# A change to a kernel

A Trainium2 kernel in raw Bass. Each change is traced through the code before it is run; then its result is given, and at the end why.

## The inputs

The reference program's inputs, by name, type and shape:

~~~text
x: float32 [8, 256, 128]
ctx_1024: float32 [8, 256, 128]
mask_BxSxS2_bf1: bool [8, 256, 256]
L0_attn_mem: float32 [64, 128]
L0_attn_wq: float32 [128, 128]
L0_attn_wk: float32 [128, 128]
L0_attn_wv: float32 [128, 128]
L0_attn_wo: float32 [128, 128]
L0_attn_w1: float32 [512, 128]
L0_attn_b1: float32 [512]
L0_attn_w2: float32 [128, 512]
L0_attn_b2: float32 [128]
L0_attn_lin1: float32 [128, 128]
L0_attn_lin2: float32 [128, 128]
L0_attn_alpha: float32 []
L0_attn_theta: float32 []
L0_xattn_wq: float32 [128, 128]
L0_xattn_bq: float32 [128]
L0_xattn_wk: float32 [128, 128]
L0_xattn_bk: float32 [128]
L0_xattn_wv: float32 [128, 128]
L0_xattn_bv: float32 [128]
L0_xattn_wo: float32 [128, 128]
L0_xattn_bo: float32 [128]
L0_ffn_router_w: float32 [8, 128]
L0_ffn_w1: float32 [8, 128, 512]
L0_ffn_w2: float32 [8, 512, 128]
L1_attn_W_Q: float32 [128, 128]
L1_attn_W_K: float32 [128, 128]
L1_attn_W_V: float32 [128, 128]
L1_xattn_igate_w: float32 [8, 384]
L1_xattn_igate_b: float32 [8]
L1_xattn_fgate_w: float32 [8, 384]
L1_xattn_fgate_b: float32 [8]
L1_xattn_out_w: float32 [128]
L1_ffn_gate_w: float32 [8, 128]
L1_ffn_gate_b: float32 [8]
L1_ffn_expert_w: float32 [8, 128, 128]
L1_ffn_expert_b: float32 [8, 128]
~~~

## The kernel

This version passes the check below. Parts that the changes do not touch are left out, as marked.

~~~python
from contextlib import ExitStack
import concourse.bass as bass
from concourse import mybir
F32 = mybir.dt.float32
BF16 = mybir.dt.bfloat16
U8 = mybir.dt.uint8
U32 = mybir.dt.uint32
ALU = mybir.AluOpType
ACT = mybir.ActivationFunctionType
AX = mybir.AxisListType
P = 128
B, S, D = 8, 256, 128
NB = 2
STEPS = B // NB
T = NB * S
NC = T // P
QC = S // P
M = 64
KW = M + S
HID = 512
FC = HID // P
H0, DH0 = 4, 32
WIN = 64
KB = P + WIN
H1, DH1 = 16, 8
# ... lines 26 to 29 left out
NEG = -float(2 ** 100)
TERMS = [(0, 0), (0, 1), (0, 2), (1, 0), (1, 1), (2, 0)]
class Signal:
    def __init__(self, sem, per=1, primed=0):
        self.sem, self.per, self.primed = sem, per, primed
    def at(self, step, n=None):
        return self.sem, step * self.per + (self.per if n is None else n) + self.primed
    def before(self, step):
        return self.sem, step * self.per + self.primed
    def prime(self, eng):
        eng.sem_inc(self.sem, self.primed)
# ... lines 41 to 43 left out
class Chain:
    def __init__(self, eng, links, step):
        self.eng, self.links, self.step, self.n = eng, links, step, 0
    def link(self, ins, apart=None):
        self.n += 1
        ins.then_inc(self.links.sem, 1)
        if apart:
            wait_apart(self.eng, apart, *self.links.at(self.step, self.n))
        else:
            self.eng.wait_ge(*self.links.at(self.step, self.n))
    def close(self):
        assert self.n == self.links.per, (self.links.sem, self.n)
def decoder_kernel(nc, a, out, parts_dram):
    with ExitStack() as ctx:
        def sb(name, shape, dt=F32, scope=ctx):
            return scope.enter_context(nc.sbuf_tensor(name, shape, dt))
        def signal(name, per=1, primed=0):
            return Signal(ctx.enter_context(nc.semaphore(name)), per, primed)
        bank = [ctx.enter_context(nc.psum_tensor(f"bank{i}", [P, 512], F32)) for i in range(8)]
        square = ["L0_attn_wqT", "L0_attn_wkT", "L0_attn_wvT", "L0_attn_woT", "L0_attn_lin1T", "L0_attn_lin2T",
# ... lines 64 to 66 left out
        w1T = sb("w1T", [P, HID])
        w2 = sb("w2", [P, HID])
        w2T = sb("w2T", [P, FC, P])
        w1T_new = sb("w1T_new", [P, HID])
        w2T_new = sb("w2T_new", [P, FC, P])
        b1 = sb("b1", [P, FC])
        b1_new = sb("b1_new", [P, FC])
        b2 = sb("b2", [P, 1])
        b2_new = sb("b2_new", [P, 1])
        b1_rows = sb("b1_rows", [P, HID])
# ... lines 77 to 79 left out
        moe_w2 = sb("moe_w2", [P, E, FC, P])
# ... lines 81 to 84 left out
        gates_w = sb("gates_w", [P, 3, 40])
# ... lines 86 to 91 left out
        ident = sb("ident", [P, P])
        ident_b = sb("ident_b", [P, P], BF16)
        ones = sb("ones", [P, P])
        ones_b = sb("ones_b", [P, P], BF16)
        before_b = sb("before_b", [P, P], BF16)
        future_b = sb("future_b", [P, P], BF16)
        past_b = sb("past_b", [P, P], BF16)
        window = sb("window", [P, KB])
        mem_mask = sb("mem_mask", [M, M])
        head_sel = sb("head_sel", [96, H1, P], BF16)
        row_sel = sb("row_sel", [96, P], BF16)
        iota_e = sb("iota_e", [P, E])
        minus_half = sb("minus_half", [P, 32])
        vT_all = sb("vT_all", [P, STEPS * T])
        hT = sb("hT", [P, FC, T + M])
# ... lines 107 to 122 stand in the diff
        exp_a = signal("exp_a", NU)
        norm_a = signal("norm_a", NU)
        pT_a = signal("pT_a", NU)
        pTa_copied = signal("pTa_copied", NU)
        pTb_copied = signal("pTb_copied", NU)
        pv_a = signal("pv_a", NU)
        oT_copied = signal("oT_copied", 2)
        swa_ready = signal("swa_ready", 2)
        vT_copied = signal("vT_copied", 2)
        zT_a = signal("zT_a", FC + 1)
        hT_a = signal("hT_a", 2 * FC)
        pred_a = signal("pred_a", 1)
# ... lines 135 to 152 stand in the diff
        q_stack = sb("q_stack", [P, H1 // 2, T], BF16)
        k_stack = sb("k_stack", [P, H1 // 2, 2, T], BF16)
        v_aug = sb("v_aug", [P, NC, H1, 32])
        neg_max = sb("neg_max", [96, S], BF16)
        seen = sb("seen", [P, E])
# ... lines 158 to 164 left out
        x_in_used = signal("x_in_used", primed=1)
        ctx_used = signal("ctx_used", primed=1)
        zT_b = signal("zT_b", FC)
        hT_b = signal("hT_b", FC)
# ... lines 169 to 193 left out
        XU = NB * H1
# ... lines 195 to 260 left out
        xin = sb("xin", [P, NB, KW], scope=scope_a)
        xtok = sb("xtok", [P, NC + 1, P], scope=scope_a)
        qT_mem = sb("qT_mem", [P, M], scope=scope_a)
        kpad = sb("kpad", [P, H0, NB, KW], scope=scope_a)
        stats = sb("stats", [P, 2, 16], scope=scope_a)
        oT = sb("oT", [P, T + M], scope=scope_a)
        vT_mem = sb("vT_mem", [P, M], scope=scope_a)
        eT = sb("eT", [P, T + M], scope=scope_a)
        etok = sb("etok", [P, NC + 1, P], scope=scope_a)
        grad1 = sb("grad1", [P, HID], scope=scope_a)
        grad2 = sb("grad2", [P, HID], scope=scope_a)
        dz_sum = sb("dz_sum", [P, HID], scope=scope_a)
        e_sum = sb("e_sum", [P, P], scope=scope_a)
        stage = ExitStack()
        qT = sb("qT", [P, T], scope=stage)
        vtok = sb("vtok", [P, NB, 3, P], scope=stage)
# ... lines 277 to 281 left out
        zt = sb("zt", [P, 2, HID], scope=stage)
        sg = sb("sg", [P, 2, HID], scope=stage)
        ht = sb("ht", [P, 2, HID], scope=stage)
        sl = sb("sl", [P, 2, HID], scope=stage)
        dz = sb("dz", [P, 2, HID], scope=stage)
# ... lines 287 to 331 left out
        mx = sb("mx", [P, QC, H1], scope=stage)
# ... lines 333 to 336 left out
        stage.close()
        stage = ExitStack()
        he = sb("he", [P, 2, FC, T], scope=stage)
        stage.close()
# ... lines 341 to 347 left out
        stage.close()
# ... lines 349 to 367 left out
        stage.close()
        stage = ExitStack()
        fb_row = sb("fb_row", [1, 1, E * P], scope=stage)
        fb_m = sb("fb_m", [1, E * P], BF16, scope=stage)
        stage.close()
        scope_b.close()
        block = ctx.enter_context(nc.Block())
# ... lines 375 to 380 stand in the diff
            (w1T[:], a["L0_attn_w1T"]), (w2[:], a["L0_attn_w2"]),
            (w2T[:], a["L0_attn_w2T"].rearrange("(k p) d -> p k d", p=P)),
            (b1[:], a["L0_attn_b1_cols"]),
            (b2[:], a["L0_attn_b2"].unsqueeze(1)),
            (b1_rows[:], a["L0_attn_b1"].partition_broadcast(P)),
            (rate[:, 0:1], a["L0_attn_alpha"].partition_broadcast(P)),
            (rate[:, 1:2], a["L0_attn_theta"].partition_broadcast(P)),
            (xtok[0:M, NC, :], a["L0_attn_mem"]),
            (xin[:, 0, 0:M], a["L0_attn_memT"]),
            (xin[:, 1, 0:M], a["L0_attn_memT"]),
        ]
        late_w = [
# ... lines 393 to 405 left out
            (gates_w[:, :, 0:8], a["L1_xattn_igate_wT"].rearrange("(j p) e -> p j e", p=P)),
            (gates_w[:, :, 32:40], a["L1_xattn_fgate_wT"].rearrange("(j p) e -> p j e", p=P)),
        ]
        late_loaded = signal("late_loaded")
        @block.sync
        def _(sp):
            out_saved.prime(sp)
# ... lines 413 to 421 stand in the diff
                sp.wait_ge(*x_in_used.before(i))
                sp.dma_start(xT_in[:], a["xT"][:, rows]).then_inc(b_x_loaded.sem, 16)
                sp.dma_start(x_in[:], a["x"].rearrange("b s d -> (b s) d")[rows, :].rearrange("(c p) d -> p c d", p=P)).then_inc(b_x_loaded.sem, 16)
                sp.wait_ge(*ctx_used.before(i))
                sp.dma_start(ctxT[:], a["ctxT"][:, rows]).then_inc(b_ctx_loaded.sem, 16)
                sp.dma_start(ctx_tok[:], a["ctx_1024"].rearrange("b s d -> (b s) d")[rows, :].rearrange("(c p) d -> p c d", p=P)).then_inc(b_ctx_loaded.sem, 16)
                sp.dma_start(mask_q[:], a["mask_BxSxS2_bf1"].rearrange("b q k -> (b q) k")[rows, :].rearrange("(c p) k -> p c k", p=P)).then_inc(b_ctx_loaded.sem, 16)
                sp.dma_start(mask_k[:], a["maskT"].rearrange("b k q -> (b k) q")[rows, :].rearrange("(c p) q -> p c q", p=P)).then_inc(b_ctx_loaded.sem, 16)
                for h in range(H2):
                    r = slice(DH2 * h, DH2 * h + DH2)
                    sp.dma_start(kpad2[r, h, :], a["ctxT"][r, rows]).then_inc(b_ctx_loaded.sem, 16)
                for n, (ready, parts, stacked) in enumerate([(k_parts_ready, k_parts, k_stacked), (q_parts_ready, q_parts, q_stacked)]):
                    sp.wait_ge(*ready.at(i))
                    sp.dma_start(parts_dram[n].rearrange("j d t -> d j t"), parts[:]).then_inc(parts_saved.sem, 16)
                    sp.wait_ge(*parts_saved.at(i, 16 * (n + 1)))
                    for s in range(2):
                        for r, term in enumerate(TERMS):
                            src = parts_dram[n, term[1 - n]].rearrange("(p s d) t -> s d p t", s=2, d=DH1)[s]
                            dst = slice(64 * s + DH1 * r, 64 * s + DH1 * (r + 1))
                            sp.dma_start(k_stack[dst, :, s, :] if n == 0 else q_stack[dst, :, :], src).then_inc(stacked.sem, 16)
                sp.wait_ge(*x_norm.at(i))
                sp.dma_start(out.rearrange("b s d -> (b s) d")[rows, :].rearrange("(c p) d -> p c d", p=P), Y[:]).then_inc(out_saved.sem, 16)
            sp.wait_ge(*out_saved.before(STEPS))
# ... lines 445 to 460 stand in the diff
            pool.iota(iota_e[:], pattern=[[1, E]], base=0, channel_multiplier=0, allow_small_or_imprecise_dtypes=True)
# ... lines 462 to 497 stand in the diff
                    else:
                        pool.wait_ge(*bias_summed.at(i, c))
                    if c == 0:
# ... lines 501 to 507 stand in the diff
                    pool.tensor_tensor(rstd[:], var_eps[:], minus_half[:, 0:NC], ALU.pow).then_inc(rstd_ready.sem, 1)
                wait_apart(pool, passed, *b_ctx_loaded.at(i))
                pool.tensor_scalar(add_q[:], mask_q[:], -1.0, -NEG, ALU.add, ALU.mult)
                pool.tensor_scalar(add_k[:], mask_k[:], -1.0, -NEG, ALU.add, ALU.mult).then_inc(masks_ready.sem, 1)
                rsqrt(1)
                pool.wait_ge(*kh_ready.at(i))
                pool_chain = Chain(pool, pool_b, i)
                pool_chain.link(pool.tensor_tensor(kr[:], kf[:], k_parts[:, 0, :], ALU.subtract), passed)
                pool_chain.link(pool.tensor_copy(k_parts[:, 1, :], kr[:]))
                pool.tensor_tensor(k_parts[:, 2, :], kr[:], k_parts[:, 1, :], ALU.subtract).then_inc(k_parts_ready.sem, 1)
# ... lines 518 to 524 left out
                pool.tensor_scalar(v2_aug[:, :, :, 0:DH2], ctx_tok[:].rearrange("p c (h d) -> p c h d", h=H2), float(DH2) ** -0.5, None, ALU.mult).then_inc(v2_ready.sem, 1)
                pool.wait_ge(*var2_ready.at(i))
                pool.tensor_tensor(hrs[:], hm[:, 2, :], minus_half[:, 0:NC * H2], ALU.pow).then_inc(rstd2_ready.sem, 1)
                rsqrt(5)
                rsqrt(6)
# ... lines 530 to 536 stand in the diff
            pe.matmul(bank[1][:, M:2 * M], w["L0_attn_wkT"][:], xin[:, 0, 0:M], start=True, stop=True).then_inc(mem_qk.sem, 1)
# ... lines 538 to 555 stand in the diff
                        pe.wait_ge(*max_a.at(i, u - 1))
                    for h in range(H0):
                        dst = s_banks(u)[h // 2]
                        col = (h % 2) * KB
                        if c is None:
                            last = pe.matmul(dst[0:M, col:col + M], qT_mem[:], kpad[:, h, 0, 0:M], start=True, stop=True)
                        else:
                            last = pe.matmul(dst[:, col:col + KB], qT[:, b * S + c * P:b * S + (c + 1) * P],
                                             kpad[:, h, b, c * P:c * P + KB], start=True, stop=True)
                    last.then_inc(scores_a.sem, 1)
                def transposes(u):
                    b, c = units[u]
                    if u == 0:
                        pe.wait_ge(*v_copied.at(i))
# ... lines 570 to 574 left out
                    for h in range(H0):
                        if c is None:
                            last = pe.transpose(bank[3][0:M, h * P:h * P + M], probs[0:M, s, h, 0:M], ident[0:M, 0:M])
                        else:
                            pe.transpose(bank[3][:, h * P:(h + 1) * P], probs[:, s, h, 0:P], ident[:])
                            last = pe.transpose(bank[4][0:WIN, h * P:(h + 1) * P], probs[:, s, h, P:KB], ident[:])
                    last.then_inc(pT_a.sem, 1)
                def outputs(u):
                    b, c = units[u]
# ... lines 584 to 586 left out
                    for h in range(H0):
                        r = slice(DH0 * h, DH0 * h + DH0)
                        if c is None:
                            last = pe.matmul(bank[1][r, 0:M], vtok[0:M, 0, 0, r], probsT_a[0:M, s, h * P:h * P + M], start=True, stop=True)
                        else:
                            dst = bank[7][r, (b * QC + c) * P:(b * QC + c + 1) * P]
                            pe.matmul(dst, vtok[:, b, c, r], probsT_a[:, s, h * P:(h + 1) * P], start=True, stop=False)
# ... lines 594 to 616 stand in the diff
                for k in range(FC):
                    last = pe.matmul(bank[4][:, 0:M], w2T[:, k, :], hT[:, k, T:T + M], start=(k == 0), stop=(k == FC - 1))
                last.then_inc(pred_a.sem, 1)
                pe.wait_ge(*e_ready.at(i))
                for c in range(NC):
                    pe.transpose(bank[7][:, c * P:(c + 1) * P], eT[:, c * P:(c + 1) * P], ident[:])
                pe.transpose(bank[1][0:M, 0:P], eT[:, T:T + M], ident[:]).then_inc(eT_tr.sem, 1)
                pe.wait_ge(*vT_copied.at(i))
                pe.wait_ge(*etok_copied.at(i))
                def z_and_dh(c):
                    n = P if c < NC else M
                    zb, db = zd_banks(c)
                    if c >= 2:
                        pe.wait_ge(*dz_ready.at(i, c - 1))
                    x_c = xin[:, c // QC, M + (c % QC) * P:M + (c % QC + 1) * P] if c < NC else xin[:, 0, 0:M]
                    pe.matmul(zb[0:n], x_c, w1T[:], start=True, stop=True)
# ... lines 633 to 638 stand in the diff
                    pe.matmul(bank[0][:], xtok[0:n, c, :], dz[0:n, s], start=(c == 0), stop=(c == NC))
                    pe.matmul(bank[3][:], etok[0:n, c, :], ht[0:n, s], start=(c == 0), stop=(c == NC)).then_inc(grads_ready.sem, 1)
                    if c + 2 <= NC:
                        z_and_dh(c + 2)
            pe.wait_ge(*grads_added.before(STEPS))
            pe.wait_ge(*bias_summed.before(STEPS))
            for k in range(FC):
                pe.matmul(bank[1][:, k:k + 1], dz_sum[:, k * P:(k + 1) * P], ones[:, 0:1], start=True, stop=True)
            pe.matmul(bank[1][:, FC:FC + 1], e_sum[:], ones[:, 0:1], start=True, stop=True)
            for k in range(FC):
                last = pe.transpose(bank[4][:, k * P:(k + 1) * P], grad2[:, k * P:(k + 1) * P], ident[:])
# ... lines 650 to 652 left out
            pe.wait_ge(late_loaded.sem, 16 * len(late_w))
            with pe.Fori(0, STEPS) as i:
                def x_transpose(n):
                    pe.wait_ge(*x_norm.at(i, n))
                    for c in range(NC):
                        last = pe.transpose(bank[7][:, c * P:(c + 1) * P], X[:, c, :], ident[:])
# ... lines 659 to 661 left out
                pe.wait_ge(*f_added.before(i))
                for k in range(FC):
                    pe.matmul(bank[4 + k][:], w1T_new[:, k * P:(k + 1) * P], xT_in[:], start=True, stop=True).then_inc(zT_b.sem, 1)
                for k in range(FC):
                    pe.wait_ge(*hT_b.at(i, k + 1))
                    last = pe.matmul(bank[2][:], w2T_new[:, k, :], hT[:, k, 0:T], start=(k == 0), stop=(k == FC - 1))
                last.then_inc(out_mem.sem, 1)
                pe.matmul(bank[3][:], w["L0_attn_lin1T"][:], vT_all[:, bass.ds(i * T, T)], start=True, stop=True).then_inc(lin1.sem, 1)
# ... lines 670 to 672 left out
                for c in range(NC):
                    last = pe.transpose(bank[5][:, c * P:(c + 1) * P], g1[:, c * P:(c + 1) * P], ident[:])
# ... lines 675 to 686 left out
                for b in range(NB):
                    for h in range(H1):
                        n = b * H1 + h
                        if h >= 4:
                            pe.wait_ge(*s_read.at(i, n - 3))
                        elif b > 0:
                            pe.wait_ge(*exp_ready.at(i, n - H1 + 13))
# ... lines 694 to 698 left out
                    pe.wait_ge(*s_read.at(i, (b + 1) * H1))
# ... lines 700 to 705 left out
                    def scores_T(h):
# ... lines 707 to 709 left out
                        for c in range(QC):
                            dst = bank[4 + h % 4][:, c * S:(c + 1) * S]
# ... lines 712 to 716 left out
                    def values(g):
                        pe.wait_ge(*exp_ready.at(i, b * H1 + 4 * g + 4))
# ... lines 719 to 753 left out
                def down(e):
                    pe.wait_ge(*he_ready.at(i, (e + 1) * FC))
# ... lines 756 to 810 left out
                for c in range(NC):
                    pe.transpose(bank[1][:, c * H2:(c + 1) * H2], ga[:, c * P:(c + 1) * P], ident[0:H2, 0:H2])
                for c in range(NC):
                    last = pe.transpose(bank[1][:, 32 + c * H2:32 + (c + 1) * H2], gm[:, c * P:(c + 1) * P], ident[0:H2, 0:H2])
# ... lines 815 to 817 left out
                def exponents(n):
# ... lines 819 to 822 left out
                    for lo, q0, width, c in ((0, b * S, S, 0), (S, b * S + P, P, 1)):
                        pe.matmul(eb[:, lo:lo + width], head_sel[:, h, :], neg_pm[:, q0:q0 + width], start=True, stop=False)
                        pe.matmul(eb[:, lo:lo + P], ident_b[:], past_b[:], start=False, stop=True)
# ... lines 826 to 842 left out
                for b in range(NB):
# ... lines 844 to 846 left out
                    for c in range(QC):
                        for g in range(2):
                            last = pe.transpose(bank[b][:, (c * 2 + g) * P:(c * 2 + g + 1) * P], o5[:, b, g, c * P:(c + 1) * P], ident[:])
# ... lines 850 to 855 left out
                for n in range(FU):
                    c, half = n // 2, n % 2
                    if n >= 4:
                        pe.wait_ge(*f_act.at(i, n - 3))
                    pe.matmul(bank[4 + n % 4][:], XT[:, c * P:(c + 1) * P], ffn_w[:, half * 512:(half + 1) * 512], start=True, stop=False)
# ... lines 861 to 899 stand in the diff
                chain = Chain(act, act_a, i)
                for c in range(NC + 1):
# ... lines 902 to 908 stand in the diff
            with act.Fori(0, STEPS) as i:
                def x_copy(n):
                    act.wait_ge(*x_tr.at(i, n))
                    act.copy(XT[:], bank[7][:]).then_inc(xt_ready.sem, 1)
                for k in range(FC):
                    act.wait_ge(*zT_b.at(i, k + 1))
                    act.activation(hT[:, k, 0:T], bank[4 + k][:], ACT.Silu, bias=b1_new[:, k:k + 1]).then_inc(hT_b.sem, 1)
# ... lines 916 to 920 left out
                act.activation(kf[:], bank[1][:], ACT.Identity, bias=x_bk[:, 0:1]).then_inc(kf_ready.sem, 1)
                act.wait_ge(*kf_ready.at(i))
                act.copy(k_parts[:, 0, :], kf[:]).then_inc(kh_ready.sem, 1)
                x_copy(1)
                for b in range(NB):
                    for h in range(H1):
                        n = b * H1 + h
# ... lines 928 to 932 left out
                    for half in range(2):
# ... lines 934 to 936 left out
                        act.copy(o_heads[:, 2 * half:2 * half + 2, :], bank[half][:].rearrange("p (g q) -> p g q", g=2)).then_inc(o_copied.sem, 1)
                act.wait_ge(*o_tok_tr.at(i))
                act.copy(o_T[:], bank[0][:]).then_inc(o_T_ready.sem, 1)
# ... lines 940 to 942 left out
                for n in range(E * FC):
                    e, k = n // FC, n % FC
# ... lines 945 to 947 left out
                    act.activation(he[:, e % 2, k, :], bank[4 + n % 4][:], ACT.Silu).then_inc(he_ready.sem, 1)
                x_copy(3)
                act.wait_ge(*qkv_c.at(i))
                act.copy(aq[:], bank[0][:]).then_inc(aq_ready.sem, 1)
                act.copy(av[:], bank[2][:].rearrange("p (c d) -> p c d", c=NC)).then_inc(aq_ready.sem, 1)
                scale = float(D) ** -0.5
                for b in range(NB):
                    act.wait_ge(*amax_ready.at(i, b + 1))
                    act.activation(ap[:, b, 0, :], bank[4 + b][:, 0:P], ACT.Exp, bias=ast[:, 1, 2 * b:2 * b + 1], scale=scale,
                                   accum_out=ast[:, 2, 2 * b:2 * b + 1])
                    act.activation(ap[:, b, 1:3, :], bank[4 + b][:, P:3 * P].rearrange("p (j k) -> p j k", j=2), ACT.Exp,
                                   bias=ast[:, 1, 2 * b + 1:2 * b + 2], scale=scale,
                                   accum_out=ast[:, 2, 2 * b + 1:2 * b + 2]).then_inc(aexp_ready.sem, 1)
                for b in range(NB):
                    act.wait_ge(*apT_ready.at(i, b + 1))
                    act.copy(apT[:, b, :], bank[6 + b][:, 0:3 * P]).then_inc(apT_copied.sem, 1)
# ... lines 964 to 967 left out
                act.activation(gl[:], cs[:], ACT.Ln, bias=1.0).then_inc(ln_ready.sem, 1)
                act.wait_ge(*cols_ready.at(i))
                act.copy(a_col[:], bank[1][:, 0:32].rearrange("p (c h) -> p c h", c=NC)).then_inc(cols_copied.sem, 1)
                act.activation(em_col[:], bank[1][:, 32:64].rearrange("p (c h) -> p c h", c=NC), ACT.Exp, scale=-1.0).then_inc(cols_copied.sem, 1)
                act.wait_ge(*cols_copied.at(i, 1))
                for n in range(MU):
# ... lines 974 to 977 left out
                    act.activation(decay[:, n % 2, 0:S], bank[4 + n % 2][:, 0:S], ACT.Exp, bias=a_col[:, b * QC, h:h + 1])
                    act.activation(decay[:, n % 2, S:S + P], bank[4 + n % 2][:, S:S + P], ACT.Exp, bias=a_col[:, b * QC + 1, h:h + 1]).then_inc(decay_ready.sem, 1)
                for b in range(NB):
                    act.wait_ge(*pv2_ready.at(i, 2 * b + 2))
                    act.copy(o5[:, b], bank[2 + b][:].rearrange("p (g q) -> p g q", g=2)).then_inc(o5_copied.sem, 1)
# ... lines 983 to 986 left out
                    act.wait_ge(*f_ready.at(i, n + 1))
                    if n >= 2:
                        act.wait_ge(*f_added.at(i, n - 1))
                    act.activation(gl_act[:, n % 2], bank[4 + n % 4][:], ACT.Gelu).then_inc(f_act.sem, 1)
        @block.vector
# ... lines 992 to 998 stand in the diff
                for b in range(NB):
                    last = dve.tensor_copy(kpad[r, h, b, 0:M], bank[1][r, M:2 * M])
            last.then_inc(mem_k_done.sem, 1)
# ... lines 1002 to 1011 stand in the diff
                    if u >= 2:
                        dve.wait_ge(*pT_a.at(i, u - 1))
                    wait_apart(dve, passed, *scores_a.at(i, u + 1))
                    mask = mem_mask if c is None else window
                    for h in range(H0):
                        src = s_banks(u)[h // 2][0:n, (h % 2) * KB:(h % 2) * KB + keys]
                        last = dve.tensor_tensor_reduce(probs[0:n, s, h, 0:keys], src, mask[0:n, 0:keys], 1.0, NEG,
# ... lines 1019 to 1038 stand in the diff
                dve.wait_ge(*pred_a.at(i))
# ... lines 1040 to 1058 stand in the diff
                chain.close()
            dve.tensor_scalar(rate[:, 2:3], rate[:, 0:1], -1.0, 1.0, ALU.mult, ALU.add)
            dve.tensor_scalar(rate[:, 3:4], rate[:, 1:2], -1.0, None, ALU.mult).then_inc(upd_dve.sem, 1)
            dve.wait_ge(upd_dve.sem, 1)
            dve.wait_ge(*upd_pe.at(0))
            pairs = [(w1T_new[:], w1T[:], grad1[:]),
                     (w2T_new[:].rearrange("p k d -> p (k d)"), w2T[:].rearrange("p k d -> p (k d)"), bank[4][:]),
                     (b1_new[:], b1[:], bank[1][:, 0:FC]), (b2_new[:], b2[:], bank[1][:, FC:FC + 1])]
# ... lines 1067 to 1073 left out
            dve.wait_ge(late_loaded.sem, 16 * len(late_w))
            pro = Chain(dve, dve_pro, 0)
            pro.link(dve.tensor_copy(fb_parts[0:1, :], ffn_b[:]))
            pro.link(dve.tensor_tensor(fb_row[:, 0], ffn_b[:], fb_parts[0:1, :], ALU.subtract))
            pro.link(dve.tensor_copy(fb_m[:], fb_row[:, 0]))
            dve.tensor_copy(fb_parts[32:33, :], fb_m[:])
            dve.tensor_tensor(fb_parts[64:65, :], fb_row[:, 0], fb_m[:], ALU.subtract).then_inc(fb_ready.sem, 1)
            with dve.Fori(0, STEPS) as i:
                chain = Chain(dve, dve_b, i)
                def layernorm(n, dst):
# ... lines 1084 to 1091 left out
                    for c in range(NC):
                        last = dve.tensor_scalar(dst[:, c, :], R[:, c, :], mv[:, c, 0:1], rstd[:, c:c + 1], ALU.subtract, ALU.mult)
# ... lines 1094 to 1097 left out
                dve.scalar_tensor_tensor(g1[:], g1[:], 1.0, vT_all[:, bass.ds(i * T, T)], ALU.add, ALU.mult)
# ... lines 1099 to 1107 left out
                dve.tensor_tensor(v_aug[:, :, :, 0:DH1], bank[2][:].rearrange("p (c h d) -> p c h d", c=NC, h=H1),
                                  x_bv_rows[:].rearrange("p (h d) -> p h d", h=H1).unsqueeze(1).to_broadcast([P, NC, H1, DH1]), ALU.add).then_inc(v_aug_ready.sem, 1)
# ... lines 1110 to 1114 left out
                dve.tensor_tensor(q_parts[:, 2, :], qr[:], q_parts[:, 1, :], ALU.subtract).then_inc(q_parts_ready.sem, 1)
                dve.wait_ge(*masks_ready.at(i))
                for b in range(NB):
                    if b > 0:
                        dve.wait_ge(*mx_tr.at(i, b))
                    for h in range(H1):
                        wait_apart(dve, passed, *s_ready.at(i, b * H1 + h + 1))
# ... lines 1122 to 1132 left out
                    dve.tensor_tensor(neg_max[64:64 + H1, :], neg_r[:], neg_m[:], ALU.subtract).then_inc(neg_max_ready.sem, 1)
# ... lines 1134 to 1153 left out
                dve.tensor_tensor(share[:, 0, :], top[:, :, 1], top[:, :, 0], ALU.subtract).then_inc(share_diff.sem, 1)
# ... lines 1155 to 1217 left out
                dve.tensor_tensor(neg_pm[64:72, :], gi[:], pb2[:], ALU.subtract).then_inc(neg_pm_ready.sem, 1)
# ... lines 1219 to 1226 left out
                for b in range(NB):
                    src = bank[b][:].rearrange("p (c h j) -> p c h j", c=QC, h=H2)
# ... lines 1229 to 1234 left out
                for b in range(NB):
                    src = bank[b][:].rearrange("p (c h j) -> p c h j", c=QC, h=H2)
# ... lines 1237 to 1287 left out
                dve.wait_ge(*out_saved.before(i))
# ... lines 1289 to 1298 left out
def kernel(**inputs):
# ... lines 1300 to 1320 left out
    parts_dram = nc.dram_tensor("parts_dram", (2, 3, D, T), _mybir.dt.bfloat16, kind="Internal").ap()
# ... lines 1322 to 1324 left out
~~~

## The check

Each version is built for the chip and then run in the instruction-level simulator with its race detector on. The run must end, and the outputs must be finite and agree with the reference within bounds. A version can fail by a data race, a semaphore race, a deadlock, NaN or inf, wrong values, a read of memory that it has not written, or a refusal by the build. The simulator fills memory that was never written with NaN and refuses most reads of bytes that still belong to an earlier tile.

## Change 1, to the kernel above

~~~diff
--- before.py
+++ after.py
@@ -107,16 +107,21 @@
         load_w = signal("load_w", 16)
         passed = signal("passed")
         const_ready = signal("const_ready")
-        pool_zero = signal("pool_zero", 14)
+        zeros_made = signal("zeros_made", 6)
+        masks_made = signal("masks_made", 11)
+        sums_zero = signal("sums_zero")
         dve_pro = signal("dve_pro", 3)
-        x_loaded = signal("x_loaded", 32)
+        xin_loaded = signal("xin_loaded", 16)
+        xtok_loaded = signal("xtok_loaded", 16)
         mem_qk = signal("mem_qk")
         mem_q_done = signal("mem_q_done")
         mem_k_done = signal("mem_k_done")
-        qkv_ready = signal("qkv_ready")
+        qk_ready = signal("qk_ready")
+        v_ready = signal("v_ready")
         q_copied = signal("q_copied", 1)
         v_copied = signal("v_copied", 6)
-        k_copied = signal("k_copied", H0)
+        k_copied = signal("k_copied", 2)
+        k_copied_too = signal("k_copied_too", 2)
         NU = NB * QC + 1
         scores_a = signal("scores_a", NU)
         max_a = signal("max_a", NU)
@@ -135,18 +140,15 @@
         e_ready = signal("e_ready", 1)
         eT_tr = signal("eT_tr", 1)
         etok_copied = signal("etok_copied", 2)
-        zd_ready = signal("zd_ready", NC + 1)
+        zd_ready = signal("zd_ready", NC + 1, primed=1)
         z_biased = signal("z_biased", NC + 1)
         sg_ready = signal("sg_ready", NC + 1)
-        h_ready = signal("h_ready", NC + 1)
-        slope_ready = signal("slope_ready", NC + 1)
         dz_ready = signal("dz_ready", NC + 1)
         bias_summed = signal("bias_summed", NC + 1, primed=1)
         grads_ready = signal("grads_ready", NC + 1, primed=1)
         grads_added = signal("grads_added", 1, primed=1)
-        dve_a = signal("dve_a", 2 * NU + 1)
+        dve_a = signal("dve_a", 2 * NU + 1 + 3 * (NC + 1))
         act_a = signal("act_a", NC + 1)
-        pool_a = signal("pool_a", 2 * (NC + 1))
         upd_pe = signal("upd_pe")
         upd_dve = signal("upd_dve")
         updated = signal("updated")
@@ -375,6 +377,8 @@
         units = [(b, c) for b in range(NB) for c in range(QC)] + [(0, None)]
         def s_banks(u):
             return (bank[5], bank[6]) if u % 2 == 0 else (bank[0], bank[2])
+        v_banks = (bank[4], bank[7])
+        mlp_banks = (bank[5], bank[6], bank[3], bank[4])
         def zd_banks(c):
             return (bank[5], bank[6]) if c % 2 == 0 else (bank[4], bank[2])
         loads_w = [(w[n][:], a[n]) for n in square] + [
@@ -413,9 +417,10 @@
             for dst, src in loads_w:
                 sp.dma_start(dst, src).then_inc(load_w.sem, 16)
             with sp.Fori(0, STEPS) as i:
+                sp.wait_ge(*zd_ready.before(i))
+                sp.dma_start(xin[:, :, M:KW], a["xT"][:, bass.ds(i * T, T)].rearrange("d (b t) -> d b t", b=NB)).then_inc(xin_loaded.sem, 16)
                 sp.wait_ge(*grads_ready.before(i))
-                sp.dma_start(xin[:, :, M:KW], a["xT"][:, bass.ds(i * T, T)].rearrange("d (b t) -> d b t", b=NB)).then_inc(x_loaded.sem, 16)
-                sp.dma_start(xtok[:, 0:NC, :], a["x"].rearrange("b s d -> (b s) d")[bass.ds(i * T, T), :].rearrange("(c p) d -> p c d", p=P)).then_inc(x_loaded.sem, 16)
+                sp.dma_start(xtok[:, 0:NC, :], a["x"].rearrange("b s d -> (b s) d")[bass.ds(i * T, T), :].rearrange("(c p) d -> p c d", p=P)).then_inc(xtok_loaded.sem, 16)
             sp.wait_ge(*updated.at(0))
             with sp.Fori(0, STEPS) as i:
                 rows = bass.ds(i * T, T)
@@ -445,16 +450,23 @@
         @block.gpsimd
         def _(pool):
             bias_summed.prime(pool)
-            for t in (ones, dz_sum, e_sum, grad1, grad2):
-                pool.memset(t[:], 1.0 if t is ones else 0.0)
-            pool.memset(gates_w[:], 0.0)
-            pool.memset(kpad[:], 0.0)
+            def select(made, tile, op, fill, base, pattern, channel):
+                made.link(pool.affine_select(out=tile, in_=tile, compare_op=op, fill=fill, base=base,
+                                             pattern=pattern, channel_multiplier=channel))
+            made = Chain(pool, zeros_made, 0)
+            made.link(pool.memset(kpad[:], 0.0))
             pool.memset(ident[:], 0.0)
+            pool.memset(window[:], 0.0)
+            made.link(pool.memset(mem_mask[:], 0.0))
+            select(made, ident[:], ALU.not_equal, 1.0, 0, [[-1, P]], 1)
+            select(made, mem_mask[:], ALU.is_ge, NEG, 0, [[-1, M]], 1)
+            select(made, window[:], ALU.is_gt, NEG, 0, [[1, KB]], -1)
+            select(made, window[:], ALU.is_ge, NEG, WIN, [[-1, KB]], 1)
+            made.close()
+            pool.memset(ones[:], 1.0).then_inc(const_ready.sem, 1)
             pool.memset(future_b[:], 0.0)
             pool.memset(past_b[:], 0.0)
             pool.memset(before_b[:], 1.0)
-            pool.memset(window[:], 0.0)
-            pool.memset(mem_mask[:], 0.0)
             pool.memset(head_sel[:], 0.0)
             pool.memset(row_sel[:], 0.0)
             pool.memset(minus_half[:], -0.5)
@@ -462,36 +474,23 @@
             for t in (q_stack, k_stack, neg_max, neg_pm, kpad2, v_aug, v2_aug, seen, fb_parts):
                 pool.memset(t[:], 0.0)
             pool.memset(ones8[:], 1.0)
-            made = Chain(pool, pool_zero, 0)
+            made = Chain(pool, masks_made, 0)
             made.link(pool.memset(ones_b[:], 1.0))
             pool.memset(v_aug[:, :, :, DH1:DH1 + 1], 1.0)
             pool.memset(v2_aug[:, :, :, DH2:DH2 + 1], float(DH2) ** -0.5)
-            for dst, src in late_w:
-                pool.dma_start(dst, src).then_inc(late_loaded.sem, 16)
-            def select(tile, op, fill, base, pattern, channel):
-                made.link(pool.affine_select(out=tile, in_=tile, compare_op=op, fill=fill, base=base,
-                                             pattern=pattern, channel_multiplier=channel))
-            select(ident[:], ALU.not_equal, 1.0, 0, [[-1, P]], 1)
-            select(future_b[:], ALU.is_ge, NEG, 0, [[-1, P]], 1)
-            select(past_b[:], ALU.is_ge, NEG, 0, [[1, P]], -1)
-            select(before_b[:], ALU.is_gt, 0.0, 0, [[1, P]], -1)
-            select(mem_mask[:], ALU.is_ge, NEG, 0, [[-1, M]], 1)
-            select(window[:], ALU.is_gt, NEG, 0, [[1, KB]], -1)
-            select(window[:], ALU.is_ge, NEG, WIN, [[-1, KB]], 1)
+            select(made, future_b[:], ALU.is_ge, NEG, 0, [[-1, P]], 1)
+            select(made, past_b[:], ALU.is_ge, NEG, 0, [[1, P]], -1)
+            select(made, before_b[:], ALU.is_gt, 0.0, 0, [[1, P]], -1)
             for part in range(3):
                 rows = slice(32 * part, 32 * part + H1)
-                select(head_sel[rows], ALU.not_equal, 1.0, 0, [[-1, H1], [0, P]], 1)
-                select(row_sel[32 * part:32 * part + 1], ALU.not_equal, 1.0, 0, [[0, P]], 1)
+                select(made, head_sel[rows], ALU.not_equal, 1.0, 0, [[-1, H1], [0, P]], 1)
+                select(made, row_sel[32 * part:32 * part + 1], ALU.not_equal, 1.0, 0, [[0, P]], 1)
+            made.link(pool.tensor_copy(ident_b[:], ident[:]))
             made.close()
-            pool.tensor_copy(ident_b[:], ident[:]).then_inc(const_ready.sem, 1)
+            pool.wait_ge(*sums_zero.at(0))
             with pool.Fori(0, STEPS) as i:
-                chain = Chain(pool, pool_a, i)
                 for c in range(NC + 1):
                     n, s = (P if c < NC else M), c % 2
-                    pool.wait_ge(*h_ready.at(i, c + 1))
-                    chain.link(pool.tensor_tensor(sl[0:n, s], sg[0:n, s], ht[0:n, s], ALU.mult))
-                    chain.link(pool.tensor_tensor(sl[0:n, s], sg[0:n, s], sl[0:n, s], ALU.subtract))
-                    pool.tensor_tensor(sl[0:n, s], sl[0:n, s], ht[0:n, s], ALU.add).then_inc(slope_ready.sem, 1)
                     pool.wait_ge(*dz_ready.at(i, c + 1))
                     if c == 0:
                         pool.wait_ge(*etok_copied.at(i))
@@ -501,7 +500,6 @@
                         pool.wait_ge(*bias_summed.before(i))
                     pool.tensor_tensor(e_sum[0:n], e_sum[0:n], etok[0:n, c, :], ALU.add)
                     pool.tensor_tensor(dz_sum[0:n], dz_sum[0:n], dz[0:n, s], ALU.add).then_inc(bias_summed.sem, 1)
-                chain.close()
             with pool.Fori(0, STEPS) as i:
                 def rsqrt(n):
                     pool.wait_ge(*var_ready.at(i, n))
@@ -530,7 +528,8 @@
                 pool_chain.close()
         @block.tensor
         def _(pe):
-            grads_ready.prime(pe)
+            for primed in (grads_ready, zd_ready):
+                primed.prime(pe)
             pe.wait_ge(load_w.sem, 16 * len(loads_w))
             pe.wait_ge(*const_ready.at(0))
             pe.matmul(bank[1][:, 0:M], w["L0_attn_wqT"][:], xin[:, 0, 0:M], start=True, stop=True)
@@ -538,18 +537,17 @@
             pe.wait_ge(*mem_q_done.at(0))
             pe.wait_ge(*mem_k_done.at(0))
             with pe.Fori(0, STEPS) as i:
-                pe.wait_ge(*x_loaded.at(i))
-                pe.wait_ge(*grads_added.before(i))
-                pe.wait_ge(*bias_summed.before(i))
-                pe.matmul(bank[0][:], w["L0_attn_wqT"][:], xin[:, :, M:KW], start=True, stop=True)
-                pe.matmul(bank[2][:], w["L0_attn_wkT"][:], xin[:, :, M:KW], start=True, stop=True)
+                pe.wait_ge(*xin_loaded.at(i))
+                pe.matmul(bank[5][:], w["L0_attn_wqT"][:], xin[:, :, M:KW], start=True, stop=True)
+                pe.matmul(bank[6][:], w["L0_attn_wkT"][:], xin[:, :, M:KW], start=True, stop=True).then_inc(qk_ready.sem, 1)
                 for b in range(NB):
                     for j, (k0, n) in enumerate([(0, P), (P, P), (2 * P, M)]):
-                        last = pe.matmul(bank[3 + b][0:n, j * P:(j + 1) * P], xin[:, b, k0:k0 + n],
+                        last = pe.matmul(v_banks[b][0:n, j * P:(j + 1) * P], xin[:, b, k0:k0 + n],
                                          w["L0_attn_wvT"][:], start=True, stop=True)
-                last.then_inc(qkv_ready.sem, 1)
+                last.then_inc(v_ready.sem, 1)
                 pe.wait_ge(*q_copied.at(i))
                 pe.wait_ge(*k_copied.at(i))
+                pe.wait_ge(*k_copied_too.at(i))
                 def scores(u):
                     b, c = units[u]
                     if u >= 2:
@@ -594,23 +592,23 @@
                             last = pe.matmul(dst, vtok[0:WIN, b, c + 1, r], probsT_b[:, s, h * P:(h + 1) * P], start=False, stop=True)
                     last.then_inc(pv_a.sem, 1)
                 scores(0)
+                pe.wait_ge(*grads_added.before(i))
+                pe.wait_ge(*bias_summed.before(i))
                 scores(1)
                 for u in range(NU):
                     transposes(u)
                     if u + 2 < NU:
                         scores(u + 2)
                     outputs(u)
-                pe.wait_ge(*oT_copied.at(i))
                 pe.wait_ge(*max_a.at(i))
-                pe.matmul(bank[0][:], w["L0_attn_woT"][:], oT[:, 0:T], start=True, stop=True).then_inc(swa_ready.sem, 1)
-                pe.matmul(bank[2][:, 0:M], w["L0_attn_woT"][:], oT[:, T:T + M], start=True, stop=True).then_inc(swa_ready.sem, 1)
                 for k in range(FC):
-                    if k >= 2:
-                        pe.wait_ge(*hT_a.at(i, k - 1))
-                    pe.matmul(bank[5 + k % 2][:], w1T[:, k * P:(k + 1) * P], xin[:, :, M:KW], start=True, stop=True).then_inc(zT_a.sem, 1)
+                    pe.matmul(mlp_banks[k][:], w1T[:, k * P:(k + 1) * P], xin[:, :, M:KW], start=True, stop=True).then_inc(zT_a.sem, 1)
                 for k in range(FC):
                     last = pe.matmul(bank[1][:, M * (k + 1):M * (k + 2)], w1T[:, k * P:(k + 1) * P], xin[:, 0, 0:M], start=True, stop=True)
                 last.then_inc(zT_a.sem, 1)
+                pe.wait_ge(*oT_copied.at(i))
+                pe.matmul(bank[0][:], w["L0_attn_woT"][:], oT[:, 0:T], start=True, stop=True).then_inc(swa_ready.sem, 1)
+                pe.matmul(bank[2][:, 0:M], w["L0_attn_woT"][:], oT[:, T:T + M], start=True, stop=True).then_inc(swa_ready.sem, 1)
                 pe.wait_ge(*hT_a.at(i))
                 for k in range(FC):
                     pe.matmul(bank[3][:], w2T[:, k, :], hT[:, k, 0:T], start=(k == 0), stop=(k == FC - 1))
@@ -633,6 +631,7 @@
                     pe.matmul(db[0:n], eT[:, c * P:c * P + n], w2[:], start=True, stop=True).then_inc(zd_ready.sem, 1)
                 z_and_dh(0)
                 z_and_dh(1)
+                pe.wait_ge(*xtok_loaded.at(i))
                 for c in range(NC + 1):
                     n, s = (P if c < NC else M), c % 2
                     pe.wait_ge(*dz_ready.at(i, c + 1))
@@ -861,39 +860,52 @@
                     pe.matmul(bank[4 + n % 4][:], row_sel[:], fb_parts[:, half * 512:(half + 1) * 512], start=False, stop=True).then_inc(f_ready.sem, 1)
         @block.scalar
         def _(act):
+            act.wait_ge(*sums_zero.at(0))
+            for dst, src in late_w:
+                act.dma_start(dst, src).then_inc(late_loaded.sem, 16)
             act.wait_ge(*mem_qk.at(0))
             act.copy(qT_mem[:], bank[1][:, 0:M]).then_inc(mem_q_done.sem, 1)
             with act.Fori(0, STEPS) as i:
-                act.wait_ge(*qkv_ready.at(i))
-                act.copy(qT[:], bank[0][:]).then_inc(q_copied.sem, 1)
+                act.wait_ge(*qk_ready.at(i))
+                act.copy(qT[:], bank[5][:]).then_inc(q_copied.sem, 1)
+                for h in range(2, H0):
+                    r = slice(DH0 * h, DH0 * h + DH0)
+                    act.copy(kpad[r, h, :, M:KW], bank[6][r].rearrange("p (b t) -> p b t", b=NB)).then_inc(k_copied_too.sem, 1)
+                act.wait_ge(*v_ready.at(i))
                 for b in range(NB):
                     for j, n in enumerate([P, P, M]):
-                        act.copy(vtok[0:n, b, j, :], bank[3 + b][0:n, j * P:(j + 1) * P]).then_inc(v_copied.sem, 1)
-                for u, (b, c) in enumerate(units):
-                    n, keys, s = (M, M, u % 2) if c is None else (P, KB, u % 2)
+                        act.copy(vtok[0:n, b, j, :], v_banks[b][0:n, j * P:(j + 1) * P]).then_inc(v_copied.sem, 1)
+                def exponentials(u):
+                    n, keys, s = (M, M, u % 2) if units[u][1] is None else (P, KB, u % 2)
                     act.wait_ge(*max_a.at(i, u + 1))
                     for h in range(H0):
                         last = act.activation(probs[0:n, s, h, 0:keys], probs[0:n, s, h, 0:keys], ACT.Exp,
                                               bias=stats[0:n, s, 4 + h:5 + h], scale=float(DH0) ** -0.5,
                                               accum_out=stats[0:n, s, 8 + h:9 + h])
                     last.then_inc(exp_a.sem, 1)
+                exponentials(0)
+                exponentials(1)
+                for u, (b, c) in enumerate(units):
+                    s = u % 2
                     act.wait_ge(*pT_a.at(i, u + 1))
                     if c is None:
                         act.copy(probsT_a[0:M, s].rearrange("p (h q) -> p h q", h=H0)[:, :, 0:M],
                                  bank[3][0:M].rearrange("p (h q) -> p h q", h=H0)[:, :, 0:M]).then_inc(pTa_copied.sem, 1)
                     else:
                         act.copy(probsT_a[:, s], bank[3][:]).then_inc(pTa_copied.sem, 1)
+                    if u + 2 < NU:
+                        exponentials(u + 2)
                 act.wait_ge(*pv_a.at(i))
                 act.copy(oT[:, 0:T], bank[7][:]).then_inc(oT_copied.sem, 1)
                 act.copy(oT[:, T:T + M], bank[1][:, 0:M]).then_inc(oT_copied.sem, 1)
-                act.wait_ge(*swa_ready.at(i))
-                act.copy(vT_mem[:], bank[2][:, 0:M]).then_inc(vT_copied.sem, 1)
                 for k in range(FC):
                     act.wait_ge(*zT_a.at(i, k + 1))
-                    act.activation(hT[:, k, 0:T], bank[5 + k % 2][:], ACT.Silu, bias=b1[:, k:k + 1]).then_inc(hT_a.sem, 1)
+                    act.activation(hT[:, k, 0:T], mlp_banks[k][:], ACT.Silu, bias=b1[:, k:k + 1]).then_inc(hT_a.sem, 1)
                 act.wait_ge(*zT_a.at(i))
                 for k in range(FC):
                     act.activation(hT[:, k, T:T + M], bank[1][:, M * (k + 1):M * (k + 2)], ACT.Silu, bias=b1[:, k:k + 1]).then_inc(hT_a.sem, 1)
+                act.wait_ge(*swa_ready.at(i))
+                act.copy(vT_mem[:], bank[2][:, 0:M]).then_inc(vT_copied.sem, 1)
                 act.wait_ge(*eT_tr.at(i))
                 act.copy(etok[:, 0:NC, :], bank[7][:].rearrange("p (c d) -> p c d", c=NC)).then_inc(etok_copied.sem, 1)
                 act.copy(etok[0:M, NC, :], bank[1][0:M, 0:P]).then_inc(etok_copied.sem, 1)
@@ -902,7 +914,7 @@
                     n, s = (P if c < NC else M), c % 2
                     act.wait_ge(*z_biased.at(i, c + 1))
                     if c >= 2:
-                        act.wait_ge(*slope_ready.at(i, c - 1))
+                        act.wait_ge(*dz_ready.at(i, c - 1))
                     chain.link(act.activation(sg[0:n, s], zt[0:n, s], ACT.Tanh, scale=0.5))
                     act.activation(sg[0:n, s], sg[0:n, s], ACT.Copy, scale=0.5, bias=0.5).then_inc(sg_ready.sem, 1)
                 chain.close()
@@ -992,7 +1004,10 @@
         def _(dve):
             for primed in (grads_added, f_added, x_in_used, ctx_used):
                 primed.prime(dve)
-            dve.wait_ge(*pool_zero.at(0, 1))
+            for t in (gates_w, dz_sum, e_sum, grad1, grad2):
+                last = dve.memset(t[:], 0.0)
+            last.then_inc(sums_zero.sem, 1)
+            dve.wait_ge(*zeros_made.at(0, 1))
             dve.wait_ge(*mem_q_done.at(0))
             for h in range(H0):
                 r = slice(DH0 * h, DH0 * h + DH0)
@@ -1002,10 +1017,10 @@
             dve.wait_ge(*const_ready.at(0))
             with dve.Fori(0, STEPS) as i:
                 chain = Chain(dve, dve_a, i)
-                dve.wait_ge(*qkv_ready.at(i))
-                for h in range(H0):
+                dve.wait_ge(*qk_ready.at(i))
+                for h in range(2):
                     r = slice(DH0 * h, DH0 * h + DH0)
-                    dve.tensor_copy(kpad[r, h, :, M:KW], bank[2][r].rearrange("p (b t) -> p b t", b=NB)).then_inc(k_copied.sem, 1)
+                    dve.tensor_copy(kpad[r, h, :, M:KW], bank[6][r].rearrange("p (b t) -> p b t", b=NB)).then_inc(k_copied.sem, 1)
                 def maxima(u):
                     b, c = units[u]
                     n, keys, s = (M, M, u % 2) if c is None else (P, KB, u % 2)
@@ -1019,20 +1034,26 @@
                                                         ALU.add, ALU.max, stats[0:n, s, h:h + 1])
                     chain.link(last)
                     dve.tensor_scalar(stats[0:n, s, 4:8], stats[0:n, s, 0:4], -float(DH0) ** -0.5, None, ALU.mult).then_inc(max_a.sem, 1)
-                maxima(0)
-                for u, (b, c) in enumerate(units):
-                    n, keys, s = (M, M, u % 2) if c is None else (P, KB, u % 2)
-                    if u + 1 < NU:
-                        maxima(u + 1)
+                def normalise(u):
+                    n, keys, s = (M, M, u % 2) if units[u][1] is None else (P, KB, u % 2)
                     dve.wait_ge(*exp_a.at(i, u + 1))
                     chain.link(dve.reciprocal(stats[0:n, s, 12:16], stats[0:n, s, 8:12]))
                     dve.tensor_tensor(probs[0:n, s, :, 0:keys], probs[0:n, s, :, 0:keys],
                                       stats[0:n, s, 12:16].unsqueeze(2).to_broadcast([n, H0, keys]), ALU.mult).then_inc(norm_a.sem, 1)
+                maxima(0)
+                maxima(1)
+                normalise(0)
+                for u, (b, c) in enumerate(units):
+                    s = u % 2
                     dve.wait_ge(*pT_a.at(i, u + 1))
                     if c is None:
                         dve.memset(probsT_b[:, s, 0:1], 0.0).then_inc(pTb_copied.sem, 1)
                     else:
                         dve.tensor_copy(probsT_b[:, s], bank[4][0:WIN]).then_inc(pTb_copied.sem, 1)
+                    if u + 2 < NU:
+                        maxima(u + 2)
+                    if u + 1 < NU:
+                        normalise(u + 1)
                 dve.wait_ge(*swa_ready.at(i, 1))
                 dve.tensor_copy(vT_all[:, bass.ds(i * T, T)], bank[0][:]).then_inc(vT_copied.sem, 1)
                 dve.wait_ge(*vT_copied.at(i))
@@ -1040,19 +1061,23 @@
                 dve.scalar_tensor_tensor(eT[:, 0:T], bank[3][:], b2[:, 0:1], vT_all[:, bass.ds(i * T, T)], ALU.add, ALU.subtract)
                 chain.link(dve.scalar_tensor_tensor(eT[:, T:T + M], bank[4][:, 0:M], b2[:, 0:1], vT_mem[:], ALU.add, ALU.subtract))
                 dve.tensor_scalar(eT[:, T:T + M], eT[:, T:T + M], float(NB), None, ALU.mult).then_inc(e_ready.sem, 1)
+                def biased(c):
+                    n, s = (P if c < NC else M), c % 2
+                    dve.wait_ge(*zd_ready.at(i, c + 1))
+                    dve.tensor_tensor(zt[0:n, s], zd_banks(c)[0][0:n], b1_rows[0:n], ALU.add).then_inc(z_biased.sem, 1)
+                biased(0)
                 for c in range(NC + 1):
                     n, s = (P if c < NC else M), c % 2
-                    zb, db = zd_banks(c)
-                    dve.wait_ge(*zd_ready.at(i, c + 1))
+                    if c < NC:
+                        biased(c + 1)
+                    dve.wait_ge(*sg_ready.at(i, c + 1))
                     if c >= 2:
                         dve.wait_ge(*grads_ready.at(i, c - 1))
-                        dve.wait_ge(*slope_ready.at(i, c - 1))
                         dve.wait_ge(*bias_summed.at(i, c - 1))
-                    dve.tensor_tensor(zt[0:n, s], zb[0:n], b1_rows[0:n], ALU.add).then_inc(z_biased.sem, 1)
-                    dve.wait_ge(*sg_ready.at(i, c + 1))
-                    dve.tensor_tensor(ht[0:n, s], zt[0:n, s], sg[0:n, s], ALU.mult).then_inc(h_ready.sem, 1)
-                    dve.wait_ge(*slope_ready.at(i, c + 1))
-                    dve.tensor_tensor(dz[0:n, s], db[0:n], sl[0:n, s], ALU.mult).then_inc(dz_ready.sem, 1)
+                    chain.link(dve.tensor_tensor(ht[0:n, s], zt[0:n, s], sg[0:n, s], ALU.mult))
+                    chain.link(dve.scalar_tensor_tensor(sl[0:n, s], sg[0:n, s], -1.0, ht[0:n, s], ALU.add, ALU.mult))
+                    chain.link(dve.tensor_tensor(sl[0:n, s], sg[0:n, s], sl[0:n, s], ALU.subtract))
+                    dve.tensor_tensor(dz[0:n, s], zd_banks(c)[1][0:n], sl[0:n, s], ALU.mult).then_inc(dz_ready.sem, 1)
                 dve.wait_ge(*grads_ready.at(i))
                 dve.tensor_tensor(grad1[:], grad1[:], bank[0][:], ALU.add)
                 dve.tensor_tensor(grad2[:], grad2[:], bank[3][:], ALU.add).then_inc(grads_added.sem, 1)
~~~

### Trace

1. Hunks in order.
- Signals: `zeros_made` (6), `masks_made` (11), `sums_zero`, `xin_loaded`/`xtok_loaded` (16), `qk_ready`, `v_ready`, `k_copied` and `k_copied_too` (2 each).
- `zd_ready` primed 1; `h_ready`, `slope_ready`, `pool_a` removed; `dve_a` gains 15.
- `v_banks` = banks 4, 7; `mlp_banks` = 5, 6, 3, 4.
- SP: the `xin` load waits on `zd_ready`, the `xtok` load on `grads_ready`.
- Pool: prologue split in two chains; `late_w` DMAs and the slope leave; the loop waits on `sums_zero`.
- PE: q, k to banks 5, 6; the `grads_added`/`bias_summed` waits move after `scores(0)`; MLP matmuls precede `oT_copied`.
- ACT: issues `late_w`, copies heads 2, 3 of `kpad`, runs exponentials ahead, copies `vT_mem` later.
- DVE: zeroes sums, reorders `maxima`/`normalise`, computes the slope.

2. Counts. NC = 4, NU = 5, FC = 4. `zeros_made`: 2 memsets + 4 selects = 6. `masks_made`: 1 + 3 + 6 + 1 = 11. `dve_a`: 5 + 5 + 1 + 15 = 26 links, equal to 2·5 + 1 + 15. All agree.

3. Priming. `zd_ready` starts at 1; `at(i, c+1)` = 5i + c + 2, `before(i)` = 5i + 1. PE increments `dz_ready`-gated `zd_ready` five times a trip: 6 after trip 0, and SP waits for 6 at i = 1. The last `xin` reader is the first matmul of `z_and_dh(4)`, and the increment sits on the following matmul. The Trainium skill, TensorE: Matmul & The Clock Gate, states that matmuls start and end in program order. This closes the `xin` reload.

4. Slope. Old: sl = sg − sg·ht + ht. New: (sg − 1)·ht, then sg − that = sg − sg·ht + ht. Same value; each read follows a `chain.link`, and operands are SBUF except `db` in PSUM, one PSUM input. `biased(c+1)` overwrites `zt` slot last read by ACT before `sg_ready` c, already waited, and by DVE's linked `ht`.

5. Bank 6 shared by two readers. DVE reads rows 0–63, ACT rows 64–127. The Trainium skill, PSUM — Partial Sum Buffer, states that different quadrants of one bank may be accessed together. ACT's `kpad` write against Pool's memset: ACT waits `qk_ready`, behind PE's `const_ready`, behind the link. Ordered.

6. New q/k/v banks at trip start. Banks 5, 6, 4 were last read by DVE for `dz`; PE waited `dz_ready.at(i, 5)` in the previous trip. Bank 7 was read before `etok_copied`, also waited. `scores(0)` overwrites 5, 6 after `q_copied`, `k_copied`, `k_copied_too`. `scores(1)` writes banks 0, 2 after `grads_added.before(i)`; `transposes(0)` writes 3, 4 after `v_copied.at(i)`, which also covers bank 7 for `outputs`.

7. Stage aliasing is in play between two stages: `qT` and `vtok` share one stage, `zt` is in the next. `zt`'s neighbours within its own stage are separate tensors.

8. The MLP matmuls. Before the change, PE ran `pe.wait_ge(*oT_copied.at(i))` ahead of all of them. Now only `pe.wait_ge(*max_a.at(i))` precedes
`pe.matmul(bank[1][:, M * (k + 1):M * (k + 2)], w1T..., xin[:, 0, 0:M], ...)`, columns 64–319 of bank 1, all 128 partitions.
ACT does `act.wait_ge(*pv_a.at(i))`, copies bank 7, then `act.copy(oT[:, T:T + M], bank[1][:, 0:M])`, all 128 partitions. `pv_a` reaches 5 on the last matmul of `outputs(4)`. From there PE runs four MLP matmuls and then the four bank 1 writes, with no wait; `max_a` was met long before. Does anything order ACT's read of bank 1 against these writes? PE's `oT_copied` wait now comes after them, and ACT waits on `zT_a` only after its copy. Nothing orders them in either direction. The columns are disjoint, but the same PSUM page states that a TensorE write and a ScalarE read on one bank and quadrant collide even at disjoint columns. This is a bank conflict on trip 0, unordered on every schedule.

9. `mlp_banks[2]` = bank 3 and `mlp_banks[3]` = bank 4. `transposes(4)` writes `bank[3][0:M]`, read by ACT's copy after `pT_a` = 5. The wait at the head of `outputs(4)` is in lines 584–586, left out; that matmul reads `probsT_a`, the copy's result, but no finding is rested on it. Bank 4 was last read by DVE at u = 3; the waits are likewise unprinted. Banks 5, 6 hold scores of unit 4, read by `maxima(4)` before `max_a` = 5: closed by the kept wait.

10. The later `woT` matmuls. Banks 0 and 2 held unit 3's scores, covered by `max_a`; `oT` is covered by `oT_copied`. ACT reaches `swa_ready` after Silu, PE's `hT_a` wait follows `swa_ready`'s increments: no cycle. `w2T` matmuls into banks 3, 4 follow `hT_a` = 8.

11. Attention reorder, progress. DVE: maxima(0), maxima(1), normalise(0), then `pT_a` 1. ACT: exp(0), exp(1), then `pT_a` 1. PE: scores 0, 1, transposes(0) needs normalise(0). Middle trip u = 2: DVE waits `pT_a` 3, runs maxima(4) after `scores(4)`, then normalise(3) after exp(3), which ACT issued at u = 1. `transposes(3)` follows. At u = 4 only ACT's copy and DVE's memset remain. No cycle appears. `stats` slot s rewritten by maxima(u+2) follows `pT_a` u+1, behind normalise(u) and exp(u).

12. Prologue. `late_w` DMAs into `gates_w` follow `sums_zero`, which rides on the last of five DVE memsets. A DMA from the ACT queue is legal for a plain copy; whether any `late_w` entry casts lies in lines 393–405, left out. `gates_w` is F32. `const_ready` no longer covers `ident_b`, `past_b`, `head_sel`; second-phase users are behind `bias_summed`, incremented in Pool's loop after `made.close()`. `dz_sum`, `e_sum` zeroing reaches Pool through `sums_zero`.

13. Gradient loop. ACT's rewrite of `sg` slot at c waits `dz_ready` c − 1, after DVE's last reads of it. `ht`, `dz` rewrites wait `grads_ready` and `bias_summed` with primed 1: `at(i, c−1)` = 5i + c, that is c − 1 real increments, covering chunk c − 2. `biased(c+1)` for c + 1 = 2 needs `z_and_dh(2)`, issued after `dz_ready` 1, which DVE gave at c = 0. `xtok` reads follow `xtok_loaded`. Progress holds.

14. Weighing. Counts, arithmetic and progress close; no printed line breaks a build rule. The one open fault in the printed lines is step 8: ACT's read of `bank[1][:, 0:M]` and PE's writes to `bank[1][:, 64:320]` lost their ordering when `oT_copied` moved below them. It arises in trip 0 on any schedule. The doubt is whether the detector flags disjoint columns of one bank; the check lists bank conflicts as races. The forecast is a data race.

Verdict before the run: it fails with a data race (chance of passing: 17 in 100).

### Result

The version failed with a data race.

~~~text
PsumBankConflict: PSUM bank conflict (core 0): Activation READ(bank1) and the earlier PE WRITE(bank1) both use PSUM bank 1, partitions 0-31, and nothing orders them: the earlier instruction is PE instruction #110 and engine Activation is only synchronized with PE instructions through #102.
Prior Instruction I-590 :  PE Matmult out=[dt.float32@bank1_set+256:[[512, 128], [1, 64]]] in=[dt.float32@xin_set:[[640, 128], [1, 64]], dt.float32@w1T_set+384:[[512, 128], [1, 128]]] start_tensor_calc=True stop_tensor_calc=True tile_size=(128, 128) tile_position=(0, 0)  update:S[zT_a]++1
Current Instruction I-1842 : ACT TensorCopy out=[dt.float32@oT_set+512:[[576, 128], [1, 64]]] in=[dt.float32@bank1_set:[[512, 128], [1, 64]]]  update:S[oT_copied]++1
~~~

## Trying a fix

Step 8 found this fault: PE instruction #110 writes `bank1_set+256`, the last bank 1 MLP matmul, while Activation, synchronized only through #102, copies `bank1_set` into `oT_set+512`. PE must wait for both `oT_copied` increments before the bank 1 group; the `mlp_banks` group can stay ahead.

~~~diff
--- before.py
+++ after.py
@@ -604,8 +604,8 @@
                 for k in range(FC):
                     pe.matmul(mlp_banks[k][:], w1T[:, k * P:(k + 1) * P], xin[:, :, M:KW], start=True, stop=True).then_inc(zT_a.sem, 1)
+                pe.wait_ge(*oT_copied.at(i))
                 for k in range(FC):
                     last = pe.matmul(bank[1][:, M * (k + 1):M * (k + 2)], w1T[:, k * P:(k + 1) * P], xin[:, 0, 0:M], start=True, stop=True)
                 last.then_inc(zT_a.sem, 1)
-                pe.wait_ge(*oT_copied.at(i))
                 pe.matmul(bank[0][:], w["L0_attn_woT"][:], oT[:, 0:T], start=True, stop=True).then_inc(swa_ready.sem, 1)
                 pe.matmul(bank[2][:, 0:M], w["L0_attn_woT"][:], oT[:, T:T + M], start=True, stop=True).then_inc(swa_ready.sem, 1)
~~~

`oT_copied.at(i)` demands both copies, so the bank 1 read ends before the first bank 1 MLP write. ACT needs only `pv_a` for these copies, so no cycle forms, and no count changes. The later `woT` matmuls still follow the wait. The remaining risk is a hidden fault at banks 3 and 4, whose protection likely rests on left-out waits in `outputs`, or elsewhere in the large reorder. The other printed orderings close, so passing is expected. Chance of passing: 84 in 100.

The patched version passed the check.

The pass confirms that the moved wait orders ACT's read before PE's writes; the patched version was not run on a chip. The patch cures the fault. It gives up only the overlap of the bank 1 MLP matmuls with ACT's `oT` copies and keeps the four `mlp_banks` matmuls ahead of the wait. The forecast's point on the waits in `outputs` is a guess at left-out lines, which the pass does not prove.

## Why change 1 failed

The deciding rule is that two engines may not use one PSUM bank and quadrant unordered, even at disjoint columns. The Trainium skill, PSUM — Partial Sum Buffer, states it. Before the change, the `oT_copied` wait stood above every MLP matmul.

By that page a chip is harmed when the accesses overlap in time: status 1004 and mostly wrong read data, here in `oT` (not run).

The trace in hindsight. Step 8 decided it.

Step 6 is false in "Banks 5, 6, 4 were last read by DVE for `dz`": only bank 6 is; banks 5 and 4 are last read for `zt`, in `biased(4)` and `biased(3)`. The `dz_ready` wait still covers them.

The doubt of step 14 is settled: the detector flags disjoint columns. Step 14 is false in "the check lists bank conflicts as races": the check's list does not name bank conflicts, and only the result shows one counted as a data race.

Steps 9 and 12 left points open on left-out lines. The patched version keeps the bank 3 and bank 4 matmuls above the wait and `late_w` on ACT, so the checker and the build accept both.

To carry over. When a PE wait is moved later, list each matmul that now runs ahead of it and check whether ACT or DVE still has a read or a write pending on the same PSUM bank and quadrant; disjoint columns give no protection.
